# A change to a kernel

A Trainium2 kernel in Tile. Each change is traced through the code before it is run; then its result is given, and at the end why.

## The reference

~~~python
import numpy as np
import jax
import jax.numpy as jnp
def _softmax(x, axis=-1):
    return jax.nn.softmax(x, axis=axis)
def _gelu(x):
    return jax.nn.gelu(x, approximate=True)
def _silu(x):
    return jax.nn.silu(x)
def _sigmoid(x):
    return jax.nn.sigmoid(x)
def _layernorm(x, axis=-1, eps=1e-05):
    m = jnp.mean(x, axis=axis, keepdims=True)
    v = jnp.var(x, axis=axis, keepdims=True)
    return (x - m) / jnp.sqrt(v + eps)
def _scatter_add(tgt, idx, src, axis=0):
    return tgt.at[idx].add(src)
def _segment_sum(src, seg, n):
    return jax.ops.segment_sum(src, seg, n)
kernel_name = 'mk_gnn_preln_d1_gnn_r16_5f8bbf'
def setup_inputs(seed: int=0):
    np.random.seed(seed)
    _w = jnp.asarray
    def _rec_inputs():
        import jax
        import jax.numpy as jnp
        _gk = jax.random.key(seed)
        x = -0.0006008 + 1.001 * jax.random.normal(jax.random.fold_in(_gk, 1), (6250, 256), jnp.float32)
        src = jax.random.randint(jax.random.fold_in(_gk, 2), (100000,), 0, 6250, jnp.int32)
        dst = jnp.minimum((6250 * jax.random.uniform(jax.random.fold_in(_gk, 3), (100000,)) ** 2.0).astype(jnp.int32), 99999)
        _o = jnp.argsort(dst, stable=True)
        src = src[_o]
        dst = dst[_o]
        return (x, src, dst)
    x, src, dst = _rec_inputs()
    def _L0_gnn_setup():
        import jax, jax.numpy as jnp
        import numpy as np
        N_NODES = 625
        N_EDGES = 20000
        IN_F, HID_F, OUT_F = (256, 512, 256)
        def _glorot(key, shape):
            lim = np.sqrt(6.0 / (shape[0] + shape[1]))
            return jax.random.uniform(key, shape, jnp.float32, -lim, lim)
        def _sage_mean(h, src, dst, n, deg, W_self, W_neigh, b):
            msum = jax.ops.segment_sum(h[src], dst, num_segments=n)
            h_neigh = msum / jnp.clip(deg, 1.0)[:, None]
            return h @ W_self + h_neigh @ W_neigh + b
        def _sage_pool(h, src, dst, n, deg, W_pool, b_pool, W_self, W_neigh, b):
            hp = jax.nn.relu(h @ W_pool + b_pool)
            hmax = jax.ops.segment_max(hp[src], dst, num_segments=n)
            hmax = jnp.where(deg[:, None] > 0, hmax, 0.0)
            return h @ W_self + hmax @ W_neigh + b
        def _sage_gcn(h, src, dst, n, deg, W_neigh, b):
            msum = jax.ops.segment_sum(h[src], dst, num_segments=n)
            h_neigh = (msum + h) / (deg + 1.0)[:, None]
            return h_neigh @ W_neigh + b
        key = jax.random.key(seed)
        ks = jax.random.split(key, 16)
        inp = {'features': jax.random.normal(ks[0], (N_NODES, IN_F), jnp.float32), 'edge_src': jax.random.randint(ks[1], (N_EDGES,), 0, N_NODES, jnp.int32), 'edge_dst': jax.random.randint(ks[2], (N_EDGES,), 0, N_NODES, jnp.int32), 'W1_self': _glorot(ks[3], (IN_F, HID_F)), 'W1_neigh': _glorot(ks[4], (IN_F, HID_F)), 'b1': jnp.zeros((HID_F,), jnp.float32), 'W2_pool': _glorot(ks[5], (HID_F, HID_F)), 'b2_pool': jnp.zeros((HID_F,), jnp.float32), 'W2_self': _glorot(ks[6], (HID_F, HID_F)), 'W2_neigh': _glorot(ks[7], (HID_F, HID_F)), 'b2': jnp.zeros((HID_F,), jnp.float32), 'W3_neigh': _glorot(ks[8], (HID_F, HID_F)), 'b3': jnp.zeros((HID_F,), jnp.float32), 'W4_self': _glorot(ks[9], (HID_F, HID_F)), 'W4_neigh': _glorot(ks[10], (HID_F, HID_F)), 'b4': jnp.zeros((HID_F,), jnp.float32), 'W_fc': _glorot(ks[11], (HID_F, OUT_F)), 'b_fc': jnp.zeros((OUT_F,), jnp.float32)}
        return inp
    _L0_gnn_all = _L0_gnn_setup()
    _L0_gnn_in = {k: v for k, v in _L0_gnn_all.items() if k in ('W1_self', 'W1_neigh', 'b1', 'W2_pool', 'b2_pool', 'W2_self', 'W2_neigh', 'b2', 'W3_neigh', 'b3', 'W4_self', 'W4_neigh', 'b4', 'W_fc', 'b_fc')}
    del _L0_gnn_all
    return {'x': x, 'src': src, 'dst': dst, 'L0_gnn_W1_self': _L0_gnn_in['W1_self'], 'L0_gnn_W1_neigh': _L0_gnn_in['W1_neigh'], 'L0_gnn_b1': _L0_gnn_in['b1'], 'L0_gnn_W2_pool': _L0_gnn_in['W2_pool'], 'L0_gnn_b2_pool': _L0_gnn_in['b2_pool'], 'L0_gnn_W2_self': _L0_gnn_in['W2_self'], 'L0_gnn_W2_neigh': _L0_gnn_in['W2_neigh'], 'L0_gnn_b2': _L0_gnn_in['b2'], 'L0_gnn_W3_neigh': _L0_gnn_in['W3_neigh'], 'L0_gnn_b3': _L0_gnn_in['b3'], 'L0_gnn_W4_self': _L0_gnn_in['W4_self'], 'L0_gnn_W4_neigh': _L0_gnn_in['W4_neigh'], 'L0_gnn_b4': _L0_gnn_in['b4'], 'L0_gnn_W_fc': _L0_gnn_in['W_fc'], 'L0_gnn_b_fc': _L0_gnn_in['b_fc']}
def reference(x, src, dst, L0_gnn_W1_self, L0_gnn_W1_neigh, L0_gnn_b1, L0_gnn_W2_pool, L0_gnn_b2_pool, L0_gnn_W2_self, L0_gnn_W2_neigh, L0_gnn_b2, L0_gnn_W3_neigh, L0_gnn_b3, L0_gnn_W4_self, L0_gnn_W4_neigh, L0_gnn_b4, L0_gnn_W_fc, L0_gnn_b_fc):
    import jax
    import jax.numpy as jnp
    def _L0_gnn_ref(features, edge_src, edge_dst, W1_self, W1_neigh, b1, W2_pool, b2_pool, W2_self, W2_neigh, b2, W3_neigh, b3, W4_self, W4_neigh, b4, W_fc, b_fc):
        import jax, jax.numpy as jnp
        import numpy as np
        N_NODES = 625
        N_EDGES = 20000
        IN_F, HID_F, OUT_F = (256, 512, 256)
        def _glorot(key, shape):
            lim = np.sqrt(6.0 / (shape[0] + shape[1]))
            return jax.random.uniform(key, shape, jnp.float32, -lim, lim)
        def _sage_mean(h, src, dst, n, deg, W_self, W_neigh, b):
            msum = jax.ops.segment_sum(h[src], dst, num_segments=n)
            h_neigh = msum / jnp.clip(deg, 1.0)[:, None]
            return h @ W_self + h_neigh @ W_neigh + b
        def _sage_pool(h, src, dst, n, deg, W_pool, b_pool, W_self, W_neigh, b):
            hp = jax.nn.relu(h @ W_pool + b_pool)
            hmax = jax.ops.segment_max(hp[src], dst, num_segments=n)
            hmax = jnp.where(deg[:, None] > 0, hmax, 0.0)
            return h @ W_self + hmax @ W_neigh + b
        def _sage_gcn(h, src, dst, n, deg, W_neigh, b):
            msum = jax.ops.segment_sum(h[src], dst, num_segments=n)
            h_neigh = (msum + h) / (deg + 1.0)[:, None]
            return h_neigh @ W_neigh + b
        n = features.shape[0]
        deg = jax.ops.segment_sum(jnp.ones(edge_dst.shape[0], features.dtype), edge_dst, num_segments=n)
        h = _sage_mean(features, edge_src, edge_dst, n, deg, W1_self, W1_neigh, b1)
        h = _sage_pool(h, edge_src, edge_dst, n, deg, W2_pool, b2_pool, W2_self, W2_neigh, b2)
        h = _sage_gcn(h, edge_src, edge_dst, n, deg, W3_neigh, b3)
        h = _sage_mean(h, edge_src, edge_dst, n, deg, W4_self, W4_neigh, b4)
        return h @ W_fc + b_fc
    h = jnp.maximum(_layernorm(x, axis=-1), 0.0)
    x = x + _L0_gnn_ref(h, src, dst, L0_gnn_W1_self, L0_gnn_W1_neigh, L0_gnn_b1, L0_gnn_W2_pool, L0_gnn_b2_pool, L0_gnn_W2_self, L0_gnn_W2_neigh, L0_gnn_b2, L0_gnn_W3_neigh, L0_gnn_b3, L0_gnn_W4_self, L0_gnn_W4_neigh, L0_gnn_b4, L0_gnn_W_fc, L0_gnn_b_fc)
    return x
_drawn_inputs = setup_inputs
def setup_inputs(seed=0):
    import zlib
    import numpy as np
    out = dict(_drawn_inputs(seed))
    spreads = {'L0_gnn_b1': (0.0, 0.1),
     'L0_gnn_b2_pool': (0.0, 0.1),
     'L0_gnn_b2': (0.0, 0.1),
     'L0_gnn_b3': (0.0, 0.1),
     'L0_gnn_b4': (0.0, 0.1),
     'L0_gnn_b_fc': (0.0, 0.1)}
    factors = {}
    for name, (base, spread) in spreads.items():
        noise = np.random.default_rng([zlib.crc32(name.encode()), seed]).standard_normal(out[name].shape)
        drawn = base * np.exp(spread * noise) if base else spread * noise
        out[name] = jnp.asarray(drawn.astype(out[name].dtype))
    for name, factor in factors.items():
        out[name] = (out[name] * factor).astype(out[name].dtype)
    return out
~~~

## The kernel

This version passes the check below. Parts that the changes do not touch are left out, as marked.

~~~python
import math
from contextlib import ExitStack
import concourse.bass as bass
import concourse.tile as tile
from concourse import mybir
from concourse.masks import make_identity
from concourse._compat import with_exitstack
F32 = mybir.dt.float32
BF16 = mybir.dt.bfloat16
F16 = mybir.dt.float16
F8 = mybir.dt.float8e4
I32 = mybir.dt.int32
AF = mybir.ActivationFunctionType
ALU = mybir.AluOpType
AX = mybir.AxisListType
PSUM = bass.MemoryType.PSUM
DRAM = bass.MemoryType.DRAM
P = 128
EPS = 1e-5
PAD = 8191
G = 4
BLOCKS = (52, 100, 220, 180, 130, 100)
# ... lines 23 to 33 stand in the diff
def _edges_between(lo, hi, E, N):
    p = math.sqrt(min(hi, N) / N) - math.sqrt(lo / N)
    return E * p + Z_SIGMA * math.sqrt(E * p * (1.0 - p))
@with_exitstack
def kernel_body(ctx, tc, *aps):
    nc = tc.nc
    keep = ctx.enter_context(tc.tile_pool(name="keep", bufs=1))
    bad = keep.tile([P, 8 + MERGED], F32, name="bad")
    nc.vector.memset(bad, 0.0)
    fast_path(tc, bad, *aps)
    with tc.tile_pool(name="fl", bufs=1) as fp, tc.tile_pool(name="flp", bufs=1, space=PSUM) as pp:
        worst = fp.tile([P, 1], F32, name="worst")
        nc.vector.tensor_reduce(worst, bad, AX.X, ALU.max)
        ones = fp.tile([P, P], F32, name="ones_f")
        nc.vector.memset(ones, 1.0)
        pw = pp.tile([P, 1], F32, name="pw_f")
        nc.tensor.matmul(pw, ones, worst, start=True, stop=True)
        odd = fp.tile([P, 1], F32, name="odd")
        nc.vector.tensor_scalar(odd, pw, 1.0, None, op0=ALU.min)
        oddI = fp.tile([P, 1], I32, name="oddI")
        nc.vector.tensor_copy(oddI, odd)
        general = nc.values_load(oddI[:1, :1], min_val=0, max_val=1)
    with tc.If(general > 0):
        general_path(tc, *aps)
@with_exitstack
def fast_path(
    ctx, tc, bad, x, src, dst,
    W1_self, W1_neigh, b1, W2_pool, b2_pool, W2_self, W2_neigh, b2,
    W3_neigh, b3, W4_self, W4_neigh, b4, W_fc, b_fc, out,
):
    nc = tc.nc
    N, FI = x.shape
    E = src.shape[0]
    FH = W1_self.shape[1]
    FO = W_fc.shape[1]
    NT = (N + P - 1) // P
    NFULL = N // P
    NREM = N - NFULL * P
    NP = NT * P
    T = (E + P - 1) // P
    EP = T * P
    KI = FI // P
    KH = FH // P
    LG = 7
    assert NT % LG == 0 and FO == FI and 2 * FO == FH and E % 16 == 0 and sum(BLOCKS) == T
    JR = (T + P - 1) // P
    EX = JR * P * P
    NG = (T + G - 1) // G
    g_of = []
    for d in range(NT):
        m, s = _edges_below(d * P, E, N)
        m1, s1 = _edges_below((d + 1) * P, E, N)
        g0 = int(max(0.0, m - s) // (G * P)) if d else 0
        g1 = NG - 1 if d == NT - 1 else min(NG - 1, int((m1 + s1) // (G * P)))
        g_of.append((g0, g1))
    JC = g_of[HUB[0]][0] * G // P
    offs = [0]
    for tb in BLOCKS:
        offs.append(offs[-1] + tb * P)
    NB = len(BLOCKS)
    b_of = []
    for d in range(NT):
        m, s = _edges_below(d * P, E, N)
        m1, s1 = _edges_below((d + 1) * P, E, N)
        lo, hi = max(0.0, m - s) if d else 0.0, m1 + s1
        bl = [b for b in range(NB) if offs[b + 1] > lo and (offs[b] < hi or b == 0)]
        if d == NT - 1 and NB - 1 not in bl:
            bl.append(NB - 1)
        b_of.append((bl[0], bl[-1]))
    H1, H3, H4 = HUB
    WT = P // WIN
    NW = WT * H4
    assert H1 <= H3 <= H4 and NW + 1 <= 3 * P
    k_of = [math.ceil(_edges_between(w * WIN, (w + 1) * WIN, E, N) / P) for w in range(NW)]
    assert all(p >= q for p, q in zip(k_of, k_of[1:]))
    row_of, spans = {}, []
    nrow = 0
    for w0, w1_ in ((0, WT * H1), (WT * H1, NW)):
        for k in range(k_of[w0]):
            n = sum(1 for w in range(w0, w1_) if k_of[w] > k)
# ... lines 114 to 118 left out
    RB = nrow // P
# ... lines 120 to 127 left out
    tab_a = dram.tile([H4, P, NT, P // 2], BF16, name="tab_a")
# ... lines 129 to 136 left out
    with tc.tile_pool(name="pads", bufs=1) as pp:
# ... lines 138 to 174 left out
    at = 0
    for g0, g1 in g_of:
        m_at.append(at)
        at += g1 - g0 + 1
# ... lines 179 to 183 left out
    def bank(pool, tag, name, shape=None, bufs=None):
        t = pool.tile([P, FH], F32, tag=tag, name=name, **({"bufs": bufs} if bufs else {}))
        if shape is None:
            return t
        n = math.prod(shape)
# ... lines 189 to 234 left out
    def merged(*lists):
        keyed = [((i + 1.0) / len(l), n, i, f) for n, l in enumerate(lists)
                 for i, f in enumerate(l)]
        return [f for _, _, _, f in sorted(keyed, key=lambda v: v[:3])]
    def build(d, A, keys, pool, psb):
        sk, mk, r0 = keys
        work = []
        for w in range(d * WT, (d + 1) * WT):
            hold = {}
            for k in range(k_of[w]):
                r = row_of[w, k] - r0
                hots = {}
                def hot(r=r, hots=hots):
                    t = pool.tile([P, P], BF16, name="ht", bufs=3)
                    nc.scalar.activation(t, iota_b, AF.Abs, bias=sk[:, r : r + 1])
                    hots[0] = pool.tile([P, P], BF16, name="hs", bufs=LOOK + 3)
                    nc.scalar.activation(hots[0], t, AF.Relu, bias=one, scale=-1.0)
                    hots[1] = pool.tile([P, NT * WIN], BF16, name="hm", bufs=LOOK + 3)
                    nc.vector.tensor_scalar(hots[1], iota_w, mk[:, r : r + 1], None,
                                            op0=ALU.is_equal)
                def run(k=k, w=w, hots=hots, hold=hold):
                    if k == 0:
                        hold[0] = bank(psb, "pb", "pb", (NT * WIN,))
                    nc.tensor.matmul(hold[0], hots[0], hots[1], start=(k == 0),
                                     stop=(k == k_of[w] - 1))
                    if k == k_of[w] - 1:
                        c = (w % WT) * WIN
                        nc.scalar.copy(A[:, :, c : c + WIN],
                                       hold[0].rearrange("p (s c) -> p s c", c=WIN),
                                       saturate=True)
                        if w % WT == WT - 1:
                            nc.sync.dma_start(tab_a[d], A.bitcast(BF16))
                work.append((hot, run))
        return work
    LOOK = 4
    class Hub:
        def __init__(self, work=()):
            self.work, self.hot_at = [], []
            self.done = 0
            self.hot = 0
            self.passed = 0
            self.add(work)
        def add(self, work):
            for w in work:
                if isinstance(w, tuple):
                    self.hot_at.append(len(self.work))
                else:
                    w = (None, w)
                self.work.append(w)
        def left(self):
            return len(self.work) - self.done
        def advance(self, to):
            while self.done < min(to, len(self.work)):
                if self.work[self.done][0]:
                    self.passed += 1
                while self.hot < min(self.passed + LOOK, len(self.hot_at)):
                    self.work[self.hot_at[self.hot]][0]()
                    self.hot += 1
                self.work[self.done][1]()
                self.done += 1
    def sums(pool, psg, table, F, srcT, keyT, jb, h, done, deep, hub, wait=0, counts=0, todo=()):
# ... lines 296 to 313 left out
        for g in range(g_of[h][0], NG):
            pg = bank(psg, "pg", "pg", (F + counts,))
            n = min(G, T - g * G)
            for k in range(n):
# ... lines 318 to 329 left out
                at = j - j0 + 1
                if at > wait:
                    hub.advance(math.ceil(len(hub.work) * (at - wait) / (T - j0 - wait)))
                if todo and next(todo[0], None) is None:
                    todo.pop(0)
            for d in range(h, NT):
# ... lines 336 to 345 left out
                if g == g1:
                    todo.append(done(d, acc.pop(d)))
        while todo:
            for _ in todo.pop(0):
                pass
    def dense(ss, block, rows, F, psd, done, extra=0):
        hold = {}
        def run(s):
# ... lines 354 to 362 left out
            if s == ss[-1]:
                done(hold[0])
# ... lines 365 to 382 left out
    def segments():
# ... lines 384 to 393 left out
        for _ in range(8):
# ... lines 395 to 423 left out
    for d in range(H1, NT):
# ... lines 425 to 435 left out
    RB1 = -(-(max(row_of[w, k] for w in range(WT * H1) for k in range(k_of[w])) + 1) // P) * P
    sk1 = w1pool.tile([P, RB1], F32, name="sk1")
    mk1 = w1pool.tile([P, RB1], F32, name="mk1")
    with ExitStack() as pro:
# ... lines 440 to 537 left out
        has = ep.tile([1, NW], F32, name="hasw")
        nc.vector.tensor_sub(has, starts[:1, 1 : NW + 1], starts[:1, :NW])
        nc.vector.tensor_tensor(has, has, room, op=ALU.is_gt)
# ... lines 541 to 561 left out
        def window_rows(b):
            got = []
            for flat in (dflat, sflat):
# ... lines 565 to 569 left out
                got.append(t)
            f = ep.tile([P, 2, P], F32, name="wrowf", bufs=2)
            nc.vector.tensor_scalar(f[:, 0, :], got[0], atF[:, b, 1:2], None, op0=ALU.subtract)
            nc.vector.tensor_copy(f[:, 1, :], got[1])
# ... lines 574 to 606 left out
        def tail_keys():
# ... lines 608 to 628 left out
            for d in range(H1, NT):
# ... lines 630 to 648 left out
            lo = g_of[H1][0] * G - JC * P
# ... lines 650 to 664 left out
        for b in range(RB1 // P):
            window_rows(b)
        window_keys(0, RB1)
        nc.vector.tensor_copy(sk1, sk[:, :RB1])
        nc.vector.tensor_copy(mk1, mk[:, :RB1])
        for g in range(NT // LG):
# ... lines 671 to 674 left out
            if RB1 // P + g < RB:
                window_rows(RB1 // P + g)
        for _ in steps:
            pass
        tail_keys()
        window_keys(RB1, RB * P)
        nc.sync.dma_start(stash_k[:, 0, :], sk)
        nc.sync.dma_start(stash_k[:, 1, :], mk)
    with ExitStack() as on:
# ... lines 684 to 686 left out
        psb = on.enter_context(tc.tile_pool(name="psb1", bufs=2, space=PSUM))
        psd = on.enter_context(tc.tile_pool(name="psd1", bufs=2, space=PSUM))
        wk = on.enter_context(tc.tile_pool(name="fl1", bufs=2))
# ... lines 690 to 722 left out
        As = [wk.tile([P, NT, P], F8, name=f"A{i}", bufs=1) for i in range(2)]
        keys = (sk1, mk1, 0)
        todo = []
        builds = [build(d, As[d % 2], keys, wk, psb) for d in range(H1)]
        denses = [dense(range(NT), lambda s, A=As[d % 2]: A[:, s, :], h0_row, FI, psd,
                        lambda acc, d=d: todo.append(done1(d, acc)), extra=1)
                  for d in range(H1)]
        work = list(builds[0])
        first = len(work)
        for d in range(H1):
            work += merged(denses[d], builds[d + 1]) if d + 1 < H1 else denses[d]
        hub = Hub(work)
        hub.advance(first)
        todo.append(segments())
        sums(wk, psg, tab_h, FI, srcT, keyT, JC * P, H1, done1, 14, hub, counts=1, todo=todo)
    layer1.close()
    def node_rows(pool, psm):
# ... lines 740 to 756 left out
        d1, has = t(), t()
        nc.vector.tensor_scalar(d1, deg, 1.0, None, op0=ALU.add)
        nc.vector.reciprocal(rgcn, d1)
        nc.vector.tensor_scalar(has, deg, 0.0, None, op0=ALU.is_gt)
# ... lines 761 to 787 left out
        for k in range(4):
            over = t()[:1, :]
            nc.vector.memset(over, 0.0)
            if k % 2:
                nc.vector.tensor_tensor(over[:, H1 : NT - 1], lim[:, k, H1 : NT - 1],
                                        beg[:1, H1 + 1 :], op=ALU.is_lt)
            else:
                nc.vector.tensor_tensor(over[:, H1:], lim[:, k, H1:], beg[:1, H1:], op=ALU.is_gt)
            nc.vector.tensor_reduce(bad[:1, 4 + k : 5 + k], over, AX.X, ALU.max)
    span3 = ctx.enter_context(tc.tile_pool(name="span3", bufs=1))
    jb = g_of[H3][0] * G
# ... lines 799 to 802 left out
    acc3 = [span3.tile([P, FH], F32, name=f"acc3_{d}") for d in range(H3)]
# ... lines 804 to 810 left out
    with tc.tile_pool(name="fl2c", bufs=1) as ck, ExitStack() as late:
        pst = late.enter_context(tc.tile_pool(name="pst2", bufs=2, space=PSUM))
        psm = late.enter_context(tc.tile_pool(name="psm2", bufs=2, space=PSUM))
        psd = late.enter_context(tc.tile_pool(name="psd2", bufs=2, space=PSUM))
        psb = late.enter_context(tc.tile_pool(name="psb2", bufs=2, space=PSUM))
# ... lines 816 to 819 left out
        skR = ck.tile([P, RB * P - RB1], F32, name="skR")
        mkR = ck.tile([P, RB * P - RB1], F32, name="mkR")
        nc.scalar.dma_start(skR, stash_k[:, 0, RB1:])
        nc.scalar.dma_start(mkR, stash_k[:, 1, RB1:])
        keepT = ck.tile([P, NB, P], F32, name="keepTf")
        contT = ck.tile([P, NB, P], F32, name="contTf")
        xmore = late.enter_context(tc.tile_pool(name="xrows2", bufs=3))
# ... lines 827 to 836 left out
                                        op=ALU.is_equal)
                nc.vector.tensor_tensor(contT[:, b, 1:], rows[:, 0, 1:], rl[:, : P - 1],
                                        op=ALU.is_equal)
                for v in (keepT, contT):
                    nc.vector.memset(v[:, b, 0:1], 0.0)
                yield
        def products2(wp):
            wfc = load_w(wp, W_fc, KH, FO, "wfcf")
            b1c, b2c, b3c, b4c = (load_col(wp, b, f"col{i}")
                                  for i, b in enumerate((b1, b2, b3, b4)))
            bfc = load_row(wp, b_fc, FO, "bfcf")
            B4 = wp.tile([P, KH, FH], F32, name="B4f")
            V = wp.tile([P, KH, FH], F32, name="Vf")
            us = wp.tile([P, KH, FH], F32, name="usf")
            b4r = wp.tile([P, FO], F32, name="b4rf")
            b2r = wp.tile([P, FH], F32, name="b2rf")
            def prod(w, rhs, put):
                return product(wp, pst, psm, w, rhs, put)
            yield from prod(W4_self, wfc, B4[:, :, :FO])
            yield from prod(W4_neigh, wfc, B4[:, :, FO:])
            yield from prod(W3_neigh, B4, V)
            yield from prod(W2_neigh, V, un)
            yield from prod(W2_self, V, us)
            yield from prod(W1_self, us, usA)
            yield from prod(W1_neigh, us, usB)
            yield from bias_rows(psm, b1c, us, prow)
            yield from bias_rows(psm, b2c, V, b2r)
            nc.vector.tensor_add(prow, prow, b2r)
            yield from bias_rows(psm, b4c, wfc, b4r, bfc)
            yield from bias_rows(psm, b3c, B4, qrow)
            nc.vector.tensor_add(qrow[:, :FO], qrow[:, :FO], b4r)
        wk = late.enter_context(tc.tile_pool(name="fl2", bufs=2))
        top = late.enter_context(ExitStack())
        wpool = top.enter_context(tc.tile_pool(name="fw2", bufs=1))
        def carry(b, last):
            pt = bank(pst, "pt", "ptcf")
            for k in range(KH):
                nc.tensor.transpose(pt[:, k * P : (k + 1) * P], last[:, k * P : (k + 1) * P], ident)
            yield
            cT = wk.tile([P, KH, P], F32, name="cTf", bufs=1)
            for k in range(KH):
                seg = wk.tile([P, P + 1], F32, name="segf", bufs=2)
                nc.vector.memset(seg[:, 0:1], 0.0)
                nc.vector.tensor_tensor_scan(
                    seg[:, 1:], keepT[:, b, :], pt[:, k * P : (k + 1) * P], 0.0,
                    op0=ALU.mult, op1=ALU.max,
                )
                nc.vector.tensor_mul(cT[:, k, :], seg[:, :P], contT[:, b, :])
            yield
            pc = bank(psm, "pm", "pcf")
            for k in range(KH):
                nc.tensor.transpose(pc[:, k * P : (k + 1) * P], cT[:, k, :], ident)
            for _ in range(4):
                yield
            fix = wk.tile([P, FH], F32, name="fixf", bufs=1)
            nc.gpsimd.indirect_dma_start(
                out=fix, out_offset=None, in_=runs[b],
                in_offset=bass.IndirectOffsetOnAxis(ap=fixI[:, b : b + 1], axis=0),
            )
            for _ in range(4):
                yield
            nc.vector.tensor_tensor(fix, fix, pc, op=ALU.max)
            nc.gpsimd.indirect_dma_start(
                out=runs[b],
                out_offset=bass.IndirectOffsetOnAxis(ap=fixI[:, b : b + 1], axis=0),
                in_=fix, in_offset=None,
            )
            for _ in range(4):
                yield
        def totals(d):
            tots = []
            for b in range(b_of[d][0], b_of[d][1] + 1):
                t = wk.tile([P, FH], F32, name="tot", bufs=4)
                nc.gpsimd.indirect_dma_start(
                    out=t, out_offset=None, in_=runs[b],
                    in_offset=bass.IndirectOffsetOnAxis(ap=rows_of[b][:, d : d + 1], axis=0),
                )
                tots.append(t)
            th = wk.tile([P, 2 * KI, P], F32, name="th2", bufs=2)
            nc.scalar.dma_start(th, tab_t[d].rearrange("p (k n) -> p k n", n=P))
# ... lines 917 to 923 stand in the diff
                nc.vector.tensor_tensor(hm, hm, t, op=ALU.max)
            yield
            pt = bank(pst, "pt", "pt_hTf", (KH, P))
            for j in range(KH):
                nc.tensor.transpose(pt[:, j, :], hm[:, j * P : (j + 1) * P], ident)
            hT = wk.tile([P, KH, P], F32, name="hTf")
            nc.scalar.copy(hT, pt)
            pm = bank(psm, "pm", "pm_prf")
            for k in range(KI):
                nc.tensor.matmul(pm, th[:, k, :], usA[:, k, :], start=(k == 0), stop=False)
            yield
            for k in range(KI):
                nc.tensor.matmul(pm, th[:, KI + k, :], usB[:, k, :], start=False, stop=False)
            yield
            for c in range(KH):
                nc.tensor.matmul(pm, hT[:, c, :], un[:, c, :], start=False, stop=(c == KH - 1))
                if c == 1:
                    yield
            pr = wk.tile([P, FH], F32, name="prf")
            nc.vector.tensor_add(pr, pm, prow)
# ... lines 944 to 950 stand in the diff
                ready.append((d, r3))
# ... lines 952 to 958 stand in the diff
        def early_products():
            batch = dict(ready)
            ss = sorted(batch)
            ready.clear()
# ... lines 963 to 969 stand in the diff
                             lambda s: batch[s], FH, psd, lambda v, d=d: add3(d, v))
                early.add([(load, work[0])] + work[1:])
# ... lines 972 to 982 stand in the diff
        at = 0
        for b in reversed(range(NB)):
            tb = BLOCKS[b]
            t0 = offs[b] // P
            prev = None
            for s0 in range(0, tb, G2):
                n = min(G2, tb - s0)
                X = (xmore if at // G2 % 2 else xpool).tile([P, G2, FH], F32, name="X2")
                for k in range(n):
                    t = t0 + s0 + k
                    nc.gpsimd.indirect_dma_start(
                        out=X[:, k, :], out_offset=None, in_=tab_p,
                        in_offset=bass.IndirectOffsetOnAxis(ap=srcI[:, t : t + 1], axis=0),
                    )
                    if s0 + k:
                        nc.vector.scalar_tensor_tensor(
                            X[:, k, :], prev, same[:, t : t + 1], X[:, k, :],
                            op0=ALU.mult, op1=ALU.max,
                        )
                    prev = X[:, k, :]
                    at += 1
                    if at > 8:
                        next(steps, None)
                        if todo and next(todo[0], 0) == 0:
                            todo.pop(0)
                    if at == MADE_AT:
                        for _ in steps:
                            pass
# ... lines 1011 to 1022 stand in the diff
                    if tiles and not ends and begun2 < NT * (at - FIRST_AT) / (T - 20 - FIRST_AT):
                        now.append(done2(tiles.pop(0)))
                        begun2 += 1
                    for g in list(now):
                        if next(g, 0) == 0:
                            now.remove(g)
                r0 = s0
                if b < MERGED:
                    r0 = s0 // 2
                    if s0 + n < tb:
                        t = t0 + s0 + 1
                        nc.vector.scalar_tensor_tensor(
                            X[:, 0, :], prev, same[:, t : t + 1], X[:, 0, :],
                            op0=ALU.mult, op1=ALU.max,
                        )
                        n = 1
                nc.sync.dma_start(
                    runs[b][r0 * P : (r0 + n) * P, :].rearrange("(g p) f -> p g f", p=P),
                    X[:, :n, :],
                )
            end = carry(b, prev)
            next(end)
            ends.append(end)
            last_b = b
        for _ in end:
            pass
        tiles += [d for d in reversed(range(NT)) if b_of[d][0] == 0]
        while tiles or now:
            if tiles and len(now) < 2:
                now.append(done2(tiles.pop(0)))
            for g in list(now):
                if next(g, 0) == 0:
                    now.remove(g)
        early.advance(len(early.work))
    def stream(pool, chunks, check):
        got = {}
        where = {(d, s): i for i, (d, s0, s1) in enumerate(chunks) for s in range(s0, s1)}
        def load(i):
            if i >= len(chunks):
                return
            d, s0, s1 = chunks[i]
            got[i] = pool.tile([P, 7, P], F8, name="ac", bufs=5)
            t = got[i][:, : s1 - s0, :]
            nc.scalar.dma_start(t.bitcast(BF16), tab_a[d, :, s0:s1, :])
            if check:
                m = pool.tile([P, 1], F32, name="am")
                many = pool.tile([P, 7, P], BF16, name="many", bufs=1)
                nc.vector.tensor_scalar(many[:, : s1 - s0, :], t, 16.0, 0.0, op0=ALU.is_ge,
                                        op1=ALU.add, accum_out=m)
                nc.vector.tensor_tensor(bad[:, 3:4], bad[:, 3:4], m, op=ALU.max)
        for i in range(4):
            load(i)
        def block(d, s):
            i = where[d, s]
            if s == chunks[i][1]:
                load(i + 4)
            return got[i][:, s - chunks[i][1], :]
        return block
    def resident(pool, table, F, s0, s1):
        zt = pool.tile([P, s1 - s0, 3 * F], BF16, name=f"zt{s0}", bufs=1)
        nc.sync.dma_start(zt, table[s0 * P : s1 * P, :].rearrange("(c p) f -> p c f", p=P))
        return {s: zt[:, s - s0, :] for s in range(s0, s1)}
    with ExitStack() as on:
        psd = on.enter_context(tc.tile_pool(name="psd3", bufs=2, space=PSUM))
        psg = on.enter_context(tc.tile_pool(name="psg3", bufs=3, space=PSUM))
# ... lines 1088 to 1095 stand in the diff
                if d < H3:
                    nc.vector.tensor_add(q, acc, acc3[d])
                    nc.vector.scalar_tensor_tensor(q, q, rgcn[:, d : d + 1], qrow,
                                                   op0=ALU.mult, op1=ALU.add)
                else:
                    if d in Z3:
                        z = Z3[d]
                    else:
                        z = wk.tile([P, 3 * FH], BF16, name="zown", bufs=2)
                        nc.sync.dma_start(z, tab_r[d * P : (d + 1) * P, :])
                        yield 1
                        yield 1
                        yield 1
                    own = bank(psm, "pm", "pm_own")
                    for part in range(3):
                        nc.tensor.matmul(own, ident_b, z[:, part * FH : (part + 1) * FH],
                                         start=(part == 0), stop=(part == 2))
                    yield 1
                    nc.vector.tensor_add(acc, acc, own)
                    nc.vector.scalar_tensor_tensor(q, acc, rgcn[:, d : d + 1], qrow,
                                                   op0=ALU.mult, op1=ALU.add)
                n = P if d < NFULL else NREM
                xr = wk.tile([P, FI], F32, name="xrf")
                nc.scalar.dma_start(xr[:n, :], x[d * P : d * P + n, :])
                q3 = wk.tile([P, 3 * FO], BF16, name="q3")
                parts(q[:, FO:], FO, q3)
                nc.sync.dma_start(tab_s[d * P : (d + 1) * P, :], q3)
                yield 1
                nc.vector.tensor_add(xr[:n, :], xr[:n, :], q[:n, :FO])
                nc.sync.dma_start(xq[d * P : d * P + n, :], xr[:n, :])
                yield 1
# ... lines 1127 to 1133 stand in the diff
            block = stream(wk, [(d, s0, s1) for d in range(H3) for s0, s1 in late], False)
            todo = []
            work = []
            for d in range(H3):
                work += dense([s for s0, s1 in late for s in range(s0, s1)], lambda s, d=d: block(d, s), lambda s: Z3[s], FH, psd,
                              lambda acc, d=d: todo.append(done3(d, acc)))
            sums(wk, psg, tab_r, FH, srcE, keyE, jb, H3, done3, 7, Hub(work), wait=14, todo=todo)
        with tc.tile_pool(name="fl4", bufs=2) as wk:
            def done4(d, acc):
                n = P if d < NFULL else NREM
                xr = wk.tile([P, FI], F32, name="xr4", bufs=3)
                nc.scalar.dma_start(xr[:n, :], xq[d * P : d * P + n, :])
                yield 1
                nc.vector.scalar_tensor_tensor(xr[:n, :], acc[:n, :], rmean[:n, d : d + 1],
                                               xr[:n, :], op0=ALU.mult, op1=ALU.add)
                nc.sync.dma_start(out[d * P : d * P + n, :], xr[:n, :])
            for s0, s1 in z4_late:
                Z4.update(resident(wk, tab_s, FO, s0, s1))
            order = [*z4_early, *z4_late]
            block = stream(wk, [(d, s0, s1) for d in range(H4) for s0, s1 in order], True)
            todo = []
            work = []
            for d in range(H4):
                work += dense([s for s0, s1 in order for s in range(s0, s1)],
                              lambda s, d=d: block(d, s), lambda s: Z4[s], FO, psd,
                              lambda acc, d=d: todo.append(done4(d, acc)))
            sums(wk, psg, tab_s, FO, srcE, keyE, jb, H4, done4, 14, Hub(work), wait=4, todo=todo)
@with_exitstack
def general_path(
    ctx: ExitStack,
    tc: tile.TileContext,
    x: bass.AP,
    src: bass.AP,
    dst: bass.AP,
    W1_self: bass.AP,
    W1_neigh: bass.AP,
    b1: bass.AP,
    W2_pool: bass.AP,
    b2_pool: bass.AP,
    W2_self: bass.AP,
    W2_neigh: bass.AP,
    b2: bass.AP,
    W3_neigh: bass.AP,
    b3: bass.AP,
    W4_self: bass.AP,
    W4_neigh: bass.AP,
    b4: bass.AP,
    W_fc: bass.AP,
    b_fc: bass.AP,
    out: bass.AP,
):
    nc = tc.nc
    N, FI = x.shape
    E = src.shape[0]
    FH = W1_self.shape[1]
    FO = W_fc.shape[1]
    NT = (N + P - 1) // P
    NFULL = N // P
    NREM = N - NFULL * P
    T = (E + P - 1) // P
    EP = T * P
    ELAST = E - (P - 1) * T
    PAD_DST = (NT + 1) * P
    ZROW = EP
    KI = FI // P
    KH = FH // P
    LG = 7
    assert NT % LG == 0 and FO == FI and 2 * FO == FH and 0 < ELAST <= T
    KEY_BITS = PAD_DST.bit_length()
    const = ctx.enter_context(tc.tile_pool(name="const", bufs=1))
    dram = ctx.enter_context(tc.tile_pool(name="dram", bufs=1, space=DRAM))
    pst = ctx.enter_context(tc.tile_pool(name="pst", bufs=2, space=PSUM))
    psm = ctx.enter_context(tc.tile_pool(name="psm", bufs=4, space=PSUM))
    psh = ctx.enter_context(tc.tile_pool(name="psh", bufs=1, space=PSUM))
    res = ctx.enter_context(tc.tile_pool(name="res", bufs=1))
    tab_h0 = dram.tile([N, FI], F32, name="tab_h0")
    tab_hp = dram.tile([N, FH], F32, name="tab_hp")
    tab_pr = dram.tile([N, FH], F32, name="tab_pr")
    tab_q = dram.tile([N, FO], F32, name="tab_q")
    run_i = dram.tile([EP + 1, FI], F32, name="run_i")
# ... lines 1214 to 1226 left out
    before = const.tile([P, P], F32, name="before")
    nc.vector.tensor_scalar(before, diff, 0.0, None, op0=ALU.is_gt)
# ... lines 1229 to 1241 left out
    with tc.tile_pool(name="edges", bufs=1) as ep:
# ... lines 1243 to 1247 left out
        def load_edges(tl, v, first, last_n):
            nc.sync.dma_start(
                tl[: P - 1, :],
                v[first : first + (P - 1) * T].rearrange("(p t) -> p t", t=T),
            )
            a = first + (P - 1) * T
# ... lines 1254 to 1272 left out
        with tc.tile_pool(name="sort", bufs=1) as sp:
# ... lines 1274 to 1340 left out
    with tc.tile_pool(name="cm", bufs=1) as cp:
# ... lines 1342 to 1386 left out
    with tc.tile_pool(name="ln", bufs=3) as lp:
# ... lines 1388 to 1448 left out
    def carry(last, run, F, op):
        with tc.tile_pool(name="carry", bufs=1) as cp:
# ... lines 1451 to 1482 left out
    def total(pool, run, i, F, bufs=6):
# ... lines 1484 to 1499 left out
    def self_part():
        with tc.tile_pool(name="self", bufs=2) as sp:
# ... lines 1502 to 1520 left out
    def weight_products():
        with tc.tile_pool(name="wt", bufs=1) as wp:
# ... lines 1523 to 1583 left out
    def node_rows():
        with tc.tile_pool(name="nr", bufs=1) as np_:
# ... lines 1586 to 1611 left out
            has = np_.tile([P, NT], F32, name="has")
# ... lines 1613 to 1629 left out
    with tc.tile_pool(name="l1", bufs=2) as wk:
# ... lines 1631 to 1655 left out
    with tc.tile_pool(name="x2", bufs=6) as xp:
        aggregate(xp, tab_hp, run_h, FH, 2, ALU.max)
    with tc.tile_pool(name="l2", bufs=2) as wk:
# ... lines 1659 to 1667 left out
    with tc.tile_pool(name="x3", bufs=6) as xp:
        aggregate(xp, tab_pr, run_h, FH, 2, ALU.add)
    with tc.tile_pool(name="l3", bufs=3) as wk:
# ... lines 1671 to 1681 left out
    with tc.tile_pool(name="x4", bufs=6) as xp:
        aggregate(xp, tab_q, run_i, FO, 4, ALU.add)
    with tc.tile_pool(name="l4", bufs=3) as wk:
# ... lines 1685 to 1717 left out
~~~

## The check

Each version is built for the chip and then run in the instruction-level simulator with its race detector on. The run must end, and the outputs must be finite and agree with the reference within bounds. A version can fail by a data race, a semaphore race, a deadlock, NaN or inf, wrong values, a read of memory that it has not written, or a refusal by the build. The simulator fills memory that was never written with NaN and refuses most reads of bytes that still belong to an earlier tile. Tile gives a tile its slot at its first write; tiles of one tag take their slots in the order in which the code first writes them, while other ready work may be reordered; a deadlock over slots is found when the kernel is built.

## Change 1, to the kernel above

~~~diff
--- before.py
+++ after.py
@@ -23,11 +23,12 @@
 MERGED = 3
 Z_SIGMA = 5.0
 WIN = 8
-HUB = (8, 16, 18)
-EARLY = (6, 38)
+HUB = (8, 18, 18)
+EARLY = (13, 49)
 MADE_AT = 64
 FIRST_AT = 112
-EARLY_AT = 250
+MADE_BY = 256
+EARLY_AT = 236
 def _edges_below(n, E, N):
     f = math.sqrt(min(n, N) / N)
     return E * f, Z_SIGMA * math.sqrt(E * f * (1.0 - f))
@@ -917,7 +918,7 @@
             return tots, th
         def done2(d):
             tots, th = totals(d)
-            for _ in range(4):
+            for _ in range(8):
                 yield
             hm = tots[0]
             for t in tots[1:]:
@@ -944,7 +945,7 @@
             yield
             if d < H3:
                 add3(d, pr)
-            r3 = early_pool[0].tile([P, 3 * FH], BF16, name="r3", bufs=2 * BATCH + 1)
+            r3 = early_pool[0].tile([P, 3 * FH], BF16, name="r3", bufs=2 * BATCH)
             parts(pr, FH, r3)
             nc.sync.dma_start(tab_r[d * P : (d + 1) * P, :], r3)
             if EARLY[0] <= d < EARLY[1]:
@@ -952,7 +953,7 @@
                 if len(ready) == BATCH or d == EARLY[0]:
                     early_products()
             yield
-        BATCH = 4
+        BATCH = 8
         ready = []
         early = Hub()
         early_pool = []
@@ -963,7 +964,7 @@
             for d in range(H3):
                 got = {}
                 def load(d=d, got=got):
-                    got[0] = early_pool[0].tile([P, BATCH, P], F8, name="ae", bufs=LOOK + 3)
+                    got[0] = early_pool[0].tile([P, BATCH, P], F8, name="ae", bufs=LOOK + 2)
                     nc.sync.dma_start(got[0][:, : len(ss), :].bitcast(BF16),
                                       tab_a[d, :, ss[0] : ss[-1] + 1, :])
                 work = dense(ss, lambda s, got=got: got[0][:, s - ss[0], :],
@@ -972,11 +973,7 @@
         todo = [chains(), node_rows(wk, psm)]
         steps = products2(wpool)
         A = wk.tile([P, NT, P], F8, name="A", bufs=1)
-        first, rest = (
-            [w for d in ds for w in build(d, A, (skR, mkR, RB1), wk, psb)]
-            for ds in (range(H1, H3), range(H3, H4))
-        )
-        hub = Hub(first + rest)
+        hub = Hub([w for d in range(H1, H4) for w in build(d, A, (skR, mkR, RB1), wk, psb)])
         tiles, begun2 = [], 0
         ends = []
         now = []
@@ -1011,12 +1008,9 @@
                         top.close()
                         early_pool.append(
                             top.enter_context(tc.tile_pool(name="early3", bufs=1)))
-                    if at <= EARLY_AT:
-                        hub.advance(math.ceil(len(first) * max(0, at - 16) / (EARLY_AT - 16)))
-                    else:
-                        hub.advance(len(first) + math.ceil(
-                            len(rest) * (at - EARLY_AT) / (T - 100 - EARLY_AT)))
-                    early.advance(early.done + math.ceil(early.left() / 40))
+                    hub.advance(math.ceil(len(hub.work) * max(0, at - 16) / (MADE_BY - 16)))
+                    if at > EARLY_AT:
+                        early.advance(early.done + math.ceil(early.left() / 30))
                     if s0 + k > 2 and ends and next(ends[0], 0) == 0:
                         ends.pop(0)
                         tiles += [d for d in reversed(range(NT)) if b_of[d][0] == last_b]
@@ -1088,8 +1082,8 @@
         psm = on.enter_context(tc.tile_pool(name="psm3", bufs=2, space=PSUM))
         zk = on.enter_context(tc.tile_pool(name="fz4", bufs=1))
         Z4 = {}
-        z4_early = ((16, 23), (23, 30), (30, 37))
-        z4_late = ((0, 7), (7, 14), (14, 16), (37, 44), (44, NT))
+        z4_early = ((18, 25), (25, 32), (32, 39))
+        z4_late = ((0, 7), (7, 14), (14, 18), (39, 45), (45, NT))
         with tc.tile_pool(name="fl3", bufs=2) as wk:
             def done3(d, acc):
                 q = wk.tile([P, FH], F32, name="q", bufs=2)
@@ -1127,7 +1121,7 @@
                 for s0, s1 in z4_early:
                     if d == s1 - 1:
                         Z4.update(resident(zk, tab_s, FO, s0, s1))
-            late = ((EARLY[1], 44), (44, NT), (0, EARLY[0]))
+            late = ((0, 7), (7, EARLY[0]))
             Z3 = {}
             for s0, s1 in late:
                 Z3.update(resident(wk, tab_r, FH, s0, s1))
~~~

### Trace

**Step 1, the hunks.**
- Constants: `HUB` is (8, 18, 18), so only H3 moves (16 to 18). `EARLY` is (13, 49). `MADE_BY` = 256 is new and `EARLY_AT` = 236.
- `done2`: eight leading yields instead of four, which touches tags `tot` and `th2`.
- `r3`: `2 * BATCH` slots, and `BATCH` is 8. That is 16 slots against 9.
- `ae`: `LOOK + 2` = 6 slots, each [P, 8, P] F8.
- One `hub` over `range(H1, H4)`, paced to end at `MADE_BY`. `early` is gated by `EARLY_AT` and drained at left/30.
- `z4_early` and `z4_late` are recut, and `late` is ((0,7),(7,13)).

**Step 2, coverage of indices.** NT is 49 and T is 782. Does each layer-3 dense block see every source tile once? Early takes `EARLY[0] <= d < EARLY[1]`, 13..48; `late` takes 0..6 and 7..12. Together they give 0..48 with no overlap. Layer 4 has 18..38 from the early part, then 0..6, 7..13, 14..17, 39..44 and 45..48, again 49 tiles. The widest chunk is 7, which fits `[P, 7, P]` in `stream`.

**Step 3, early loads of Z4.** Could `resident(zk, tab_s, FO, 18, 25)` run before a row of it is written? It fires when `d == s1 - 1`, that is at 24. Rows from 18 up belong to `sums`, whose groups end in rising d, and `todo` is drained from its head. Rows 0..17 come from the hub at other times, but no early chunk holds them now that H3 is 18. A start left at 16 would have been exposed; 18 is right.

**Step 4, window rows.** H4 stays 18 and H1 stays 8, so `NW`, `k_of`, `row_of`, RB and RB1 do not move. `range(H3, H4)` is empty, and the new hub comprehension builds 8..17, the same work as first + rest.

**Step 5, is `tab_a[d]` written before `early` reads it?** The batches now read `tab_a[d]` for d in 0..17. Tiles 0..7 are from layer 1. For w in 128..287 the expected count is about 158 down to 105 edges, plus 5 sigma (63 down to 51): 221 down to 156, so `k_of` is 2. Each d costs 16 × 2 = 32 works, 320 in all, over 240 steps. Tile 8+j is complete at `at` = 16 + 24(j+1): tile 16 at 232, tile 17 at 256.
`early` starts at 237, so tile 17 is the suspect. Its load needs `passed` = 14, which is the start of work 8·13 = 104, taking one work per s. From 144 left, ceil(left/30) takes 5 for nine steps to 99, 4 for three to 87, 3 for nine to 60, then 2 per step. Left reaches 40 after 32 steps and 38 after 33. The load is emitted at about 236 + 33 = 269, after 256. In one step `hub.advance` also precedes `early.advance`. The margin is 13 steps, and the read follows the write in program order.

**Step 6, is batch 0 the only work then?** Tile i (d = 48-i) starts when `begun2 < 49*(at-112)/650`, about 112 + 13.3i. Block 5 ends at 100, and its carry releases d = 38..48 near 114. `r3` comes about 13 yields after the start. Batch 0 (i = 7) closes near 219 and batch 1 (i = 15) near 325. So the count in step 5 holds. If dense emits more entries per d, the load's index scales with them and so does the rate; the ratio stays.

**Step 7, `r3` slots.** From i = 16 on, tile i reuses the slot of an earlier tile whose readers are done. Can its old readers be emitted only afterwards, with `pr` and `acc3` closing a cycle? Batch 0 drains from 237: about 50 steps to 30 left, then 30 more, near 315. `r3` for i = 16 is written near 338. Batch 1: 325 to about 404, needed at 445. Batch 2: 431 to about 510, needed at 551. Batch 3 closes near 537 and batch 4 (d = 16..13, four tiles, by `d == EARLY[0]`) near 590. Tile i = 40 comes after 650 (block 2's release is near 644), and FIFO order has batch 3 gone by then. Batch 4 ends near 655, before i = 48. No cycle forms; sixteen slots are enough.

**Step 8, contiguity of a batch.** The load slices `ss[0] : ss[-1] + 1`. Tiles start in falling d and each `done2` has equal yields, so batches are 48..41, 40..33, 32..25, 24..17, 16..13. All are contiguous, and the last uses 4 of 8 columns.

**Step 9, `ae` slots.** With `passed` = p, the live tiles are p-1 through p+3, five of them. Six slots hold them.

**Step 10, the longer wait in `done2`.** Steady spacing of 13 steps against roughly 14 yields leaves about two live, fitting `th2` with 2 and `tot` with 4. Near 644 four tiles start on consecutive steps, and a third `th2` must wait for the first one's matmuls. Those depend on earlier gathers, `usA`, `psm` and `pst`, none on the third tile. With four yields the third also began before the first was read. Other ready work may go ahead, so this delays and does not lock.

**Step 11, layer 3.** Tiles 38..48 now take the `zown` path: seven `next` calls each, one tile per 8 to 9 steps. Hub results add three calls per 17 steps. The load on `todo` is near 1 per step, so any backlog is a tile or so. `todo` is FIFO, and its head never waits for a later accumulator. The hub reaches its full length at the last t.

**Step 12, own term for d = 16, 17.** `done2` adds `pr` under `if d < H3`, and `done3` uses `acc3[d]` under the same test. Both follow H3 and `acc3` has H3 tiles. The body of `add3` is left out.

**Step 13, space.** `early3` becomes 16·3072 + 6·1024 = 55,296 bytes, from 31,232. `acc3` grows by 4,096. It takes the place of `fw2`, which holds at least 32 KiB in printed tiles plus `product` temporaries that are left out. The total cannot be formed, and this remains the main open risk. Layer 3 loses 12,288 bytes of resident rows.

**Step 14, forecast.** No fault was found. The riskiest new access is the early load of `tab_a[17]`, closed by `hub.advance(...(MADE_BY - 16))` reaching its end at 256 against a load near 269. SBUF space at `early3` is the residual doubt. The forecast is a pass.

Verdict before the run: it passes the check (chance of passing: 84 in 100).

### Result

The version passed the check. It also gave the right result on a Trainium2 chip.

## Why change 1 passed

A near version produced NaN or inf:

~~~text
NonfiniteError: tab_s_69 has 196608 nan elements, 28.57142857142857%
~~~

From that version to this one:

~~~diff
--- before.py
+++ after.py
@@ -1083,6 +1083,6 @@
         zk = on.enter_context(tc.tile_pool(name="fz4", bufs=1))
         Z4 = {}
-        z4_early = ((16, 23), (23, 30), (30, 37))
-        z4_late = ((0, 7), (7, 14), (14, 16), (37, 44), (44, NT))
+        z4_early = ((18, 25), (25, 32), (32, 39))
+        z4_late = ((0, 7), (7, 14), (14, 18), (39, 45), (45, NT))
         with tc.tile_pool(name="fl3", bufs=2) as wk:
             def done3(d, acc):
~~~

The easiest place to break was the early load of layer-4 rows. `Z4.update(resident(zk, tab_s, FO, s0, s1))` fires inside `done3` when `d == s1 - 1`, so every row of that chunk must already have been stored, by that `done3` call or by earlier ones. With `HUB` at (8, 18, 18), tiles 18 and up finish in `sums` in rising d and pass through `todo` in that order. Tiles 0 to 17 are hub results, and the hub is paced to finish only with the last edge tile. The line that keeps the load right is `z4_early = ((18, 25), (25, 32), (32, 39))`, whose first chunk starts at H3.

The near version kept `((16, 23), (23, 30), (30, 37))`. Its first chunk fires at d = 22 and takes tiles 16 and 17, which the hub has not yet produced. The message fits exactly: a seven-tile chunk of `tab_s` has 7 · 128 · 768 = 688128 elements, and two tiles are 2 · 128 · 768 = 196608, or 28.57 %. The simulator fills DRAM that was never written with NaN. Tile orders a read only after writes that the code issues earlier, so the later store cannot help. The rule comes from the code and the check's NaN fill.

The trace in hindsight. Step 3 decided it and named the near version's fault: "A start left at 16 would have been exposed".
Step 5 is false in "takes 5 for nine steps to 99, 4 for three to 87": ceil(left/30) gives 5 for five steps to 119, then 4 for eight to 87. The total of 32 steps to 40 left, and the load near 269, stand.
Step 7 is false in "about 50 steps to 30 left": it is 5 + 8 + 9 + 15 = 37, so batch 0 drains near 303 instead of 315. Batch 1 ends near 392. Its "Batch 2: 431" is also early: `not ends` holds tile i = 23 back until block 3's carry is done at 427, so batch 2 closes near 440 and ends near 507. By the same drain count batch 4 ends near 643, not 655. The slot margins only grow.
Steps 12 and 13 rested partly on left-out lines (`add3`, `product`). The pass settles the space doubt and the slot doubts of steps 7 and 10.

To carry over. When the boundary between tiles finished in order and tiles finished late by interleaved work moves, recheck each early bulk read of their output table: every row in its range must be stored by code issued before the trigger.
